# A change to a kernel

A Trainium2 kernel in raw Bass. Each change is traced through the code before it is run; then its result is given, and at the end why.

## The inputs

From the reference program:

~~~python
kernel_name = 'mk_adaln_d2_jaxref_r8_abd6d9'
~~~

The reference program's inputs, by name, type and shape:

~~~text
L0_attn_x: float32 [1, 1024, 256]
L0_attn_Wq: float32 [2048, 256]
L0_attn_Wk: float32 [512, 256]
L0_attn_Wv: float32 [512, 256]
L0_attn_Wo: float32 [256, 2048]
L0_attn_q_scale: float32 [128]
L0_attn_k_scale: float32 [128]
L0_ffn_w_gate: float32 [256, 64]
L0_ffn_w_shared_up: float32 [256, 128]
L0_ffn_w_shared_down: float32 [64, 256]
L0_ffn_w_up: float32 [64, 256, 64]
L0_ffn_w_down: float32 [64, 32, 256]
L0_c: float32 [1, 256]
L0_wmod: float32 [256, 1536]
L1_attn_log_A_diag: float32 [128]
L1_attn_B_mat: float32 [128, 256]
L1_attn_C_mat: float32 [256, 128]
L1_attn_D_vec: float32 [256]
L1_attn_ln_w: float32 [256]
L1_attn_ln_b: float32 [256]
L1_ffn_gate_weight: float32 [8, 256]
L1_ffn_gate_up_proj: float32 [8, 1024, 256]
L1_ffn_down_proj: float32 [8, 256, 512]
L1_c: float32 [1, 256]
L1_wmod: float32 [256, 1536]
~~~

## The kernel

This version passes the check below. Parts that the changes do not touch are left out, as marked.

~~~python
import concourse.bass as bass
from concourse import mybir
from contextlib import ExitStack
F32 = mybir.dt.float32
F32R = mybir.dt.float32r
BF16 = mybir.dt.bfloat16
I32 = mybir.dt.int32
U32 = mybir.dt.uint32
ALU = mybir.AluOpType
ACT = mybir.ActivationFunctionType
AX = mybir.AxisListType
P = 128
T, D = 1024, 256
NT = T // P
KC = D // P
NG, HPG, HD = 4, 4, 128
# ... lines 17 to 33 left out
NEWTON = 3
PHASES = 2 * NG
HEADS = PHASES * HPG
# ... lines 37 to 47 stand in the diff
NUNITS = 3
ROTATING = (4, 5, 7)
PV_BANK = 6
def step_of(n):
    m, qi = divmod(n, 4)
    return m, m // (2 * HPG), (m // HPG) % 2, m % HPG, qi
def blocks(n):
    m, g, c, h, qi = step_of(n)
    return 4 * c + qi + 1
def head_at(n, lag):
    m, r = divmod(n - lag, 4)
    return m if r == 0 and 0 <= m < HEADS else None
def prob_blocks_at(n):
    out = []
    for k, early in ((n - 3, False), (n - 2, True)):
        if not 0 <= k < STEPS:
            continue
        m, g, c, h, qi = step_of(k)
        for u in range((blocks(k) + 3) // 4):
            waits_a_step = c == 1 and qi == 0 and u == 1
# ... lines 68 to 72 left out
    for half in range(PHASES):
# ... lines 74 to 86 left out
    for half in range(PHASES):
# ... lines 88 to 92 left out
def bank_plan():
    order, at, groups, needed, first_unit, whole_head = [], {}, 0, {}, {}, {}
    for n in range(FIRST, LAST):
        row = at.setdefault(n, [])
        def take(kind, index, detail=None):
            row.append((kind, index, detail, len(order)))
            order.append((kind, index))
        for k, u, j0, nb in prob_blocks_at(n):
            take("p", groups, (k, u, j0, nb))
            groups += 1
            needed[k] = groups
            m = k // 4
            if u == 0:
                first_unit[m] = groups
# ... lines 107 to 119 stand in the diff
    base, free = [], []
    for m in range(HEADS):
        base.append(len(free))
        if (m // HPG) % 2:
            free += [NP * m + 1, NP * m + 3]
        else:
            free.append(NP * m + 3)
# ... lines 127 to 129 left out
def program(nc, x_d, w_attn_d, w_out_d, qk_scale_d, gate0_d, ffn0_d, c_d, wmod_d, const_d,
            ssm_vec_d, bmat_d, cmat_d, lnwb_d, gate1_d, gate_up_d, down1_d, out_d, wt0_d, rows1_d, pairs1_d):
    ctx = ExitStack()
    def sem(name):
        return ctx.enter_context(nc.semaphore(name))
    def keep(name, shape, dt=F32):
        return ctx.enter_context(nc.sbuf_tensor(name, shape, dt))
    with ctx:
        x = keep("x", [P, NT, D])
        ident = keep("ident", [P, P])
# ... lines 140 to 149 left out
        gates = keep("gates", [P, 4, D])
# ... lines 151 to 157 left out
        idle = keep("idle", [P, 1])
# ... lines 159 to 161 left out
        def stage(*specs):
            with ExitStack() as s:
                return [s.enter_context(nc.sbuf_tensor(name, shape, dt)) for name, shape, dt in specs]
        (hT_hi, hT_lo) = stage(("hT_hi", [P, KC, T], F32R), ("hT_lo", [P, KC, T], F32R))
        (xg, xgT, hidT, yo) = stage(
            ("xg", [P, NXG, D], F32), ("xgT", [P, 2, KC, SLOTS1], F32), ("hidT", [P, 2, H1 // P, SLOTS1], F32),
            ("yo", [P, NYO, D], F32))
        keep("under_hT", [P, 2 * KC * T])
        first_layer = ExitStack()
# ... lines 171 to 197 stand in the diff
        wdn = keep("wdn", [P, E1, H1 // P, D])
        hT_b = keep("hT_b", [P, KC, T])
# ... lines 200 to 242 left out
        ps = ctx.enter_context(nc.psum_tensor("ps", [P, 8, 512], F32))
        (setup_loaded, x_loaded, consts_ready, c_tanh, c_ready, mod_done, mod_ready, vec_step, ln_normed,
         ln_transposed, h_full, h_hi, h_lo, wqkv_raw_in, wqkv_high, wqkv_ready, wo_raw_in, wo_high, wo_ready,
# ... lines 246 to 258 stand in the diff
         z_transposed, stored) = [sem(n) for n in (
            "gate_loaded logits_done logits_exp shifted sel_ready counted wc_ready "
            "wc_transposed wT_ready wT_stored w_ready up_done tanh_done silu_done gated weighted "
            "hid_hi_done hid_lo_done down_done ssm_loaded a_step u_done scanned hc_done z_ready "
            "z_transposed stored").split()]
        w_raw_in = [sem(f"w_raw_in{b}") for b in range(NB)]
        wbc_in = [sem(f"wbc_in{b}") for b in range(NB)]
        w_high = sem("w_high")
        xg_in = [sem(f"xg_in{b}") for b in range(NXG)]
        yo_out = [sem(f"yo_out{b}") for b in range(NYO)]
        y_in = [sem(f"y_in{b}") for b in range(4)]
        (w1_loaded, rows_stored, chosen_ready, counted1, map_ready, mapped, slots_ready, owners_ready, xg_transposed,
         xgT_ready, gate_done, value_done, tanh1_done, fa1_done, hid1_done, hid_transposed, hidT_ready, expert_done,
         y_ready, y_summed) = [sem(n) for n in (
            "w1_loaded rows_stored chosen_ready counted1 map_ready mapped slots_ready owners_ready xg_transposed "
            "xgT_ready gate_done value_done tanh1_done fa1_done hid1_done hid_transposed hidT_ready expert_done "
            "y_ready y_summed").split()]
        w_scaled = sem("w_scaled")
        one_ready = sem("one_ready")
        first_mod_loaded = sem("first_mod_loaded")
        rest_mod_loaded = sem("rest_mod_loaded")
        mod1_loaded = sem("mod1_loaded")
        mod_copied = sem("mod_copied")
        banks_marked = sem("banks_marked")
# ... lines 283 to 288 stand in the diff
        def walk(eng, f, body, start=0):
            peel = FF[f]["peel"]
# ... lines 291 to 297 left out
        def _(sp):
            sp.dma_start(ccol[:], c_d).then_inc(setup_loaded, 16)
            sp.dma_start(const[:], const_d).then_inc(setup_loaded, 16)
            sp.dma_start(wmod[:, :, 0:2 * D], wmod_d[:, 0, :, 0:2 * D]).then_inc(first_mod_loaded, 16)
# ... lines 302 to 315 stand in the diff
                sp.dma_start(w_raw[:, low % NB, :], src[pos]).then_inc(w_raw_in[low % NB], 16)
            def load_combine(f, row, pos, low):
# ... lines 318 to 324 stand in the diff
            for kc in range(KC):
                sp.dma_start(wmod1[kc], wmod_d[:, 1, kc, :]).then_inc(mod1_loaded, 16)
            sp.dma_start(svec[:], ssm_vec_d).then_inc(ssm_loaded, 16)
            sp.dma_start(bT[:], bmat_d).then_inc(ssm_loaded, 16)
            sp.dma_start(cT[:], cmat_d).then_inc(ssm_loaded, 16)
            sp.dma_start(lnwb[:], lnwb_d.unsqueeze(0).to_broadcast([P, 2, D])).then_inc(ssm_loaded, 16)
            sp.dma_start(wgate1[:], gate1_d).then_inc(ssm_loaded, 16)
            sp.dma_start(wdn[:], down1_d).then_inc(w1_loaded, 16)
            sp.wait_ge(wT_ready, 1)
            sp.dma_start(wt0_d, wT[0:E0, :]).then_inc(wT_stored, 16)
            sp.wait_ge(wT_stored, 16)
# ... lines 336 to 341 left out
            sp.wait_ge(down_done, 2 * (1 + IT0))
            for e in range(E1):
                sp.dma_start(wgu[:, e, :], gate_up_d[:, e, :]).then_inc(w1_loaded, 16)
            rows1 = rows1_d.rearrange("(t p) d -> p t d", p=P)
            for hf in range(2):
                sp.wait_ge(ln_normed, 3 * NT + 4 * hf + 4)
                sp.dma_start(rows1[:, 4 * hf:4 * hf + 4, :], xn_b[:, 4 * hf:4 * hf + 4, :]).then_inc(rows_stored, 16)
            for b in range(NYO):
                sp.wait_ge(yo_out[b], 16 * len(range(b, NB1, NYO)))
# ... lines 351 to 356 left out
            for hf in range(2):
                sp.wait_ge(x_out, hf + 1)
                sp.dma_start(out_rows[:, 4 * hf:4 * hf + 4, :], x[:, 4 * hf:4 * hf + 4, :]).then_inc(stored, 16)
            sp.wait_ge(stored, 32)
        @block.gpsimd
        def _(pool):
            nc.gpsimd.memset(one[:], 1.0).then_inc(one_ready, 1)
            pool.wait_ge(one_ready, 1)
            def split(raw, hi, lo, raw_in, value, high, high_value, ready):
                pool.wait_ge(raw_in, value)
                nc.gpsimd.tensor_tensor(hi, raw, one[:].to_broadcast(list(raw.shape)) if len(raw.shape) == 2 else
                                        one[:].unsqueeze(2).to_broadcast(list(raw.shape)),
# ... lines 369 to 410 stand in the diff
                    b = low % NB
                    if low >= FF[f]["reuse"]:
# ... lines 413 to 415 left out
                    nc.gpsimd.tensor_tensor(down_rows, down_rows, gates[:, 2 * f + 1, :],
                                            ALU.mult).then_inc(w_scaled, 1)
                    pool.wait_ge(w_scaled, pos + (base + 1))
                    split(w_raw[:, b, :], w_hi[:, b, :], w_lo[:, b, :], w_raw_in[b],
# ... lines 420 to 425 left out
            nc.gpsimd.tensor_tensor(x_b[:], x[:], lnwb[:, 1:2, :].to_broadcast([P, NT, D]),
                                    ALU.add).then_inc(x_shifted, 1)
# ... lines 428 to 446 left out
        def _(act):
            act.dma_start(x[:], x_d.rearrange("(t p) d -> p t d", p=P)).then_inc(x_loaded, 16)
            act.wait_ge(setup_loaded, 48)
            nc.scalar.activation(cth[:], ccol[:], ACT.Tanh, scale=0.5).then_inc(c_tanh, 1)
# ... lines 451 to 456 left out
            nc.scalar.activation(iota[:], const[:, 3 * P:4 * P], ACT.Copy).then_inc(consts_ready, 1)
            def modulate(n, layer, col):
# ... lines 459 to 461 left out
                for hf in range(2):
                    for kc in range(KC):
# ... lines 464 to 466 left out
                        nc.scalar.activation(cols, ps[:, 4 + b, :], ACT.Identity,
                                             bias=modc[:, layer, col + kc:col + kc + 1],
                                             scale=opc[:, layer, col + 2 + kc:col + 3 + kc]
# ... lines 470 to 473 left out
                        nc.scalar.activation(hT_hi[:, kc, hf * 512:hf * 512 + 512], cols,
                                             ACT.Copy).then_inc(h_hi, 1)
            act.wait_ge(wqkv_raw_in, 16)
            nc.scalar.activation(wqkv_hi[:], wqkv_raw[:], ACT.Copy).then_inc(wqkv_high, 1)
            modulate(0, 0, 0)
            def probs_high(index, detail, place):
                k, u, j0, nb = detail
                m, g, c, h, qi = step_of(k)
                unit = UNIT_BASE[m] + u
                act.wait_ge(p_transposed, index + 1)
                if unit >= NUNITS:
                    act.wait_ge(pv_done, UNIT_FREE[unit - NUNITS])
                nc.scalar.activation(pT_hi[:, unit % NUNITS, 0:nb, qi * P:(qi + 1) * P],
                                     ps[:, ROTATING[place % 3], 0:nb * P].rearrange("p (j t) -> p j t", j=nb),
                                     ACT.Copy).then_inc(pT_hi_done, 1)
            def softmax_step(n):
# ... lines 490 to 498 stand in the diff
                                     accum_out=rsum[:, m % 2, qi:qi + 1]).then_inc(exp_done, 1)
            def keys_values(j, bank):
                act.wait_ge(kv_projected, j + 1)
                nc.scalar.activation(sqk[:], ps[:, bank, 0:HD], ACT.Square,
                                     accum_out=rs_in[:, 16 + j % 4:17 + j % 4]).then_inc(key_sums, 1)
                nc.scalar.activation(v_hi[:, j % 16, :], ps[:, bank, HD:2 * HD], ACT.Copy).then_inc(v_split, 1)
                act.wait_ge(key_sums, j + 1)
            def queries(j, bank):
                act.wait_ge(projected, j + 1)
                if j >= 1:
                    act.wait_ge(square_sums, j)
                nc.scalar.activation(sq[:], ps[:, bank, :], ACT.Square).then_inc(squares, 1)
                if j >= 2:
                    act.wait_ge(q_transposed, j - 1)
                nc.scalar.activation(q_f[:, j % 2, :], ps[:, bank, :], ACT.Copy).then_inc(q_copied, 1)
            def queries_high(j, bank):
                act.wait_ge(q_transposed, j + 1)
                t = j % NT
                nc.scalar.activation(qT_hi[:, :, t * P:(t + 1) * P],
                                     ps[:, bank, :].rearrange("p (h t) -> p h t", h=HPG),
                                     ACT.Copy, scale=qks[:, 0:1]).then_inc(qT_hi_done, 1)
            def keys_high(half, bank):
# ... lines 521 to 532 stand in the diff
                if 0 <= n < STEPS:
                    softmax_step(n)
                for kind, index, detail, place in BANK_AT[n]:
                    bank = ROTATING[place % 3]
                    if kind == "kv":
                        keys_values(index, bank)
                    elif kind == "q":
                        queries(index, bank)
                    elif kind == "qt":
# ... lines 542 to 555 stand in the diff
                    act.wait_ge(weighted, pos * 2 + (2 * (base - back) + hf + 1))
                    if 2 * (base + low - back) + hf - 1 > 0:
                        act.wait_ge(down_done, pos * 2 + (2 * (base - back) + hf - 1))
                    nc.scalar.activation(hid_hi[:, hf, :], fc[:, hf, :], ACT.Copy).then_inc(hid_hi_done, 1)
                def half_tanh(pos, low, hf):
# ... lines 561 to 563 left out
                    nc.scalar.activation(th[:, hf, :], ps[:, 4 + 2 * hf, :], ACT.Tanh,
                                         scale=0.5).then_inc(tanh_done, 1)
# ... lines 566 to 568 left out
                for b in (0, 3):
                    nc.scalar.activation(ps[:, b, :], x[:, 2 * b:2 * b + 2, :].rearrange("p r d -> p (r d)"),
                                         ACT.Copy).then_inc(x_in_sum, 1)
# ... lines 572 to 583 left out
            nc.scalar.activation(sig[:], ps[:, 0, :].rearrange("p (t e) -> p t e", t=NT), ACT.Exp,
                                 scale=-1.0).then_inc(logits_exp, 1)
# ... lines 586 to 590 left out
            nc.scalar.activation(a_disc[:], a_t[:], ACT.Exp, scale=-1.0).then_inc(a_step, 1)
# ... lines 592 to 594 left out
            def tokens_in(b):
# ... lines 596 to 598 left out
                for kc in range(KC):
                    nc.scalar.activation(xgT[:, b % 2, kc, :], ps[:, 0, kc * P:(kc + 1) * P], ACT.Identity,
                                         bias=modc[:, 1, 4 + kc:5 + kc],
                                         scale=opc[:, 1, 6 + kc:7 + kc]).then_inc(xgT_ready, 1)
            def hidden_in(b):
# ... lines 604 to 606 left out
                nc.scalar.activation(hidT[:, b % 2, :, :].rearrange("p c s -> p (c s)"), ps[:, 1, :],
                                     ACT.Copy).then_inc(hidT_ready, 1)
            tokens_in(0)
            for b in range(NB1 + 1):
                if b < NB1:
# ... lines 612 to 614 left out
                    nc.scalar.activation(th1[:, b % 2, :], ps[:, 4 + b % 2, :], ACT.Tanh,
                                         scale=0.5).then_inc(tanh1_done, 1)
# ... lines 617 to 621 left out
        def _(dve):
# ... lines 623 to 649 left out
            def normalise(src, dst, tiles):
                for t in tiles:
                    nc.vector.tensor_scalar(dst[:, t, :], src(t), mv[:, t, 0:1], rs_y[:, t:t + 1],
                                            ALU.subtract, ALU.mult).then_inc(ln_normed, 1)
# ... lines 654 to 659 left out
            def split_input(n):
                hT = hT_of[n]
                for hf in range(2):
                    for kc in range(KC):
                        dve.wait_ge(h_hi, 4 * min(n, 2) + 2 * hf + kc + 1)
                        s = slice(hf * 512, hf * 512 + 512)
                        nc.vector.tensor_tensor(hT_lo[:, kc, s], hT[:, kc, s], hT_hi[:, kc, s],
                                                ALU.subtract).then_inc(h_lo, 1)
# ... lines 668 to 672 left out
            nc.vector.tensor_copy(csb[:], csil[:].unsqueeze(2).to_broadcast([P, 4, P])).then_inc(c_ready, 1)
# ... lines 674 to 678 left out
            nc.vector.tensor_scalar(opc[:, 0, 0:4], ps[:, 0, 0:4], 1.0, None, ALU.add).then_inc(mod_ready, 1)
            split_input(0)
            dve.wait_ge(mod_done, 2)
            nc.vector.tensor_copy(modc[:, 0, 4:8], ps[:, 2, 0:4])
            nc.vector.tensor_scalar(opc[:, 0, 4:8], ps[:, 2, 0:4], 1.0, None, ALU.add)
# ... lines 684 to 689 stand in the diff
                ins.then_inc(qk_norm_step, 1)
                dve.wait_ge(qk_norm_step, norm_steps[0])
            def norm_part(half, part):
                v, y, t = rs_in[:, 0:20], rs_y[:, 0:20], rs_t[:, 0:20]
                if part == 0:
                    dve.wait_ge(key_sums, 4 * half + 4)
                    dve.wait_ge(square_sums, 4 * half + 4)
                    norm_link(nc.vector.tensor_scalar(v, v, 1.0 / HD, EPS_Q, ALU.mult, ALU.add))
# ... lines 698 to 703 left out
                else:
                    t0 = 4 * (half % 2)
                    norm_link(nc.vector.tensor_scalar(rqs[:, t0:t0 + 4, :].rearrange("p t h -> p (t h)"),
                                                      rs_y[:, 0:16], HD ** -0.5, None, ALU.mult))
            def row_bias(n):
                m, g, c, h, qi = step_of(n)
                w = blocks(n) * P
                pair = 2 * (n % 2)
# ... lines 712 to 723 stand in the diff
                unit = UNIT_BASE[m] + u
                dve.wait_ge(pT_hi_done, index + 1)
                dst = (slice(None), unit % NUNITS, slice(0, nb), slice(qi * P, (qi + 1) * P))
                nc.vector.tensor_tensor(pT_lo[dst],
                                        ps[:, ROTATING[place % 3], 0:nb * P].rearrange("p (j t) -> p j t", j=nb),
                                        pT_hi[dst], ALU.subtract).then_inc(pT_lo_done, 1)
            def keys_values(j, bank):
# ... lines 731 to 733 left out
                nc.vector.tensor_copy(k_f[:, j % 4, :], ps[:, bank, 0:HD]).then_inc(keys_copied, 1)
                nc.vector.tensor_tensor(v_lo[:, j % 16, :], ps[:, bank, HD:2 * HD], v_hi[:, j % 16, :],
                                        ALU.subtract).then_inc(kv_copied, 1)
            def query_sums(j):
                dve.wait_ge(squares, j + 1)
                nc.vector.reduce_sum(rs_in[:, HPG * (j % 4):HPG * (j % 4) + HPG],
                                     sq[:].rearrange("p (h d) -> p h d", d=HD), AX.X).then_inc(square_sums, 1)
            def queries_low(j, bank):
                dve.wait_ge(qT_hi_done, j + 1)
                t = j % NT
                nc.vector.scalar_tensor_tensor(
                    qT_lo[:, :, t * P:(t + 1) * P], ps[:, bank, :].rearrange("p (h t) -> p h t", h=HPG),
                    qks[:, 0:1], qT_hi[:, :, t * P:(t + 1) * P], ALU.mult, ALU.subtract).then_inc(qT_lo_done, 1)
            def keys_low(half, bank):
                dve.wait_ge(kT_hi_done, half + 1)
                nc.vector.scalar_tensor_tensor(kT_lo[:, half % 3, :], ps[:, bank, :], qks[:, 1:2],
# ... lines 750 to 777 stand in the diff
                        keys_values(index, bank)
                    elif kind == "q":
                        query_sums(index)
                    elif kind == "qt":
                        queries_low(index, bank)
                    elif kind == "kt":
                        keys_low(index, bank)
                    elif kind == "y":
                        add_output(index, bank)
                chain = norm_part_at(n)
# ... lines 788 to 794 stand in the diff
                nc.vector.tensor_copy(wT[0:width, :], ps[0:width, 1:3, :].rearrange("p b t -> p (b t)")
                                      ).then_inc(wT_ready, 1)
            def ffn(f, width):
                base, total, cused = FF[f]["base"], FF[f]["total"], FF[f]["cused"]
                def low_half(pos, hf, back):
                    dve.wait_ge(hid_hi_done, pos * 2 + (2 * (base - back) + hf + 1))
                    nc.vector.tensor_tensor(hid_lo[:, hf, :], fc[:, hf, :], hid_hi[:, hf, :],
                                            ALU.subtract).then_inc(hid_lo_done, 1)
                def gate_half(pos, hf):
                    k1 = 2 * base + hf + 1
                    dve.wait_ge(tanh_done, pos * 2 + k1)
                    nc.vector.scalar_tensor_tensor(fa[:, hf, :], th[:, hf, :], 1.0, ps[:, 4 + 2 * hf, :],
                                                   ALU.add, ALU.mult).then_inc(silu_done, 1)
# ... lines 808 to 810 left out
                def tile(pos, turn, low, gated_before=False):
                    buf = low % NB
                    for hf in range(2):
# ... lines 814 to 829 left out
                        elif low > 0:
# ... lines 831 to 835 left out
                nc.vector.tensor_copy(ps[:, 1:3, :], x[:, 2:6, :].rearrange("p (b r) d -> p b (r d)", b=2)
                                      ).then_inc(x_in_sum, 1)
# ... lines 838 to 844 stand in the diff
            split_input(1)
            dve.wait_ge(logits_exp, 1)
# ... lines 847 to 884 left out
            nc.vector.tensor_scalar(opd[:], svec[:, 1:1 + KC], 1.0, None, ALU.add).then_inc(gates1_ready, 1)
# ... lines 886 to 895 left out
            for hf in range(2):
                dve.wait_ge(u_done, hf + 1)
                nc.vector.tensor_tensor_scan(hs[:, hf * 512:hf * 512 + 512], a_disc[:].to_broadcast([P, 512]),
                                             ps[:, hf, :], 0.0 if hf == 0 else hs[:, 511:512], ALU.mult,
                                             ALU.add).then_inc(scanned, 1)
                dve.wait_ge(scanned, hf + 1)
            for hf in range(2):
                for mc in range(KC):
# ... lines 904 to 906 left out
                    nc.vector.scalar_tensor_tensor(zT[:, mc, s], hT_b[:, mc, s], opd[:, mc:mc + 1], ps[:, 4 + b, :],
                                                   ALU.mult, ALU.add).then_inc(z_ready, 1)
# ... lines 909 to 958 left out
            place = ws[:, :, 0:E1]
# ... lines 960 to 995 left out
            for b in range(NB1):
                dve.wait_ge(tanh1_done, b + 1)
                nc.vector.scalar_tensor_tensor(fa1[:, b % 2, :], th1[:, b % 2, :], 1.0, ps[:, 4 + b % 2, :],
                                               ALU.add, ALU.mult).then_inc(fa1_done, 1)
# ... lines 1000 to 1018 left out
        def _(pe):
            def three(out, w_hi_, w_lo_, m_hi, m_lo, start, stop):
                nc.tensor.matmul(out, w_hi_, m_hi, start=start, stop=False, skip_group_check=True)
                nc.tensor.matmul(out, w_hi_, m_lo, start=False, stop=False, skip_group_check=True)
                return nc.tensor.matmul(out, w_lo_, m_hi, start=False, stop=stop, skip_group_check=True)
# ... lines 1024 to 1060 left out
            def bank_free(place):
                if place < 3:
                    return
# ... lines 1064 to 1071 stand in the diff
                    pe.wait_ge(kv_copied, index + 1)
                elif kind == "q":
                    pe.wait_ge(q_copied, index + 1)
                elif kind == "qt":
                    pe.wait_ge(qT_lo_done, index + 1)
                else:
                    pe.wait_ge(kT_lo_done, index + 1)
            def project(out, t, cols):
                tok = slice(t * P, (t + 1) * P)
# ... lines 1081 to 1084 left out
            def scores(n):
                m, g, c, h, qi = step_of(n)
# ... lines 1087 to 1089 left out
                if h == 0:
                    pe.wait_ge(qT_lo_done, NT * g + 4 * c + qi + 1)
                    if qi == 0:
                        pe.wait_ge(kT_lo_done, 2 * g + c + 1)
                if n >= 2:
                    pe.wait_ge(exp_done, n - 1)
# ... lines 1096 to 1102 left out
            def transpose_probs(index, detail, place):
                k, u, j0, nb = detail
                bank_free(place)
                pe.wait_ge(exp_done, k + 1)
                for j in range(nb):
                    ins = nc.tensor.transpose(ps[:, ROTATING[place % 3], j * P:(j + 1) * P],
                                              prob[:, k % 3, (j0 + j) * P:(j0 + j + 1) * P], ident[:])
                ins.then_inc(p_transposed, 1)
            def weigh_values(m, r):
# ... lines 1112 to 1118 stand in the diff
                    t = (NT * g + j) % 16
                    ins = three(ps[:, PV_BANK, q0:512], v_hi[:, t, :], v_lo[:, t, :], pT_hi[:, u, j % 4, q0:512],
# ... lines 1121 to 1134 stand in the diff
                if 0 <= n < STEPS:
                    scores(n)
                for kind, index, detail, place in BANK_AT[n]:
                    if kind == "p":
                        transpose_probs(index, detail, place)
                for r in range(NP):
                    m = head_at(n, PVLAG + r)
                    if m is not None:
                        weigh_values(m, r)
                for kind, index, detail, place in BANK_AT[n]:
                    bank = ROTATING[place % 3]
                    if kind == "kv":
# ... lines 1147 to 1149 left out
                        project(ps[:, bank, 0:2 * HD], index % NT, slice(HPG * HD, QKV)).then_inc(kv_projected, 1)
                    elif kind == "q":
                        bank_free(place)
                        project(ps[:, bank, :], index % NT, slice(0, HPG * HD)).then_inc(projected, 1)
                    elif kind == "qt":
                        bank_free(place)
                        pe.wait_ge(q_copied, index + 1)
                        for h in range(HPG):
                            ins = nc.tensor.transpose(ps[:, bank, h * P:(h + 1) * P],
                                                      q_f[:, index % 2, h * HD:(h + 1) * HD], ident[:])
                        ins.then_inc(q_transposed, 1)
                    elif kind == "kt":
                        bank_free(place)
                        pe.wait_ge(k_normed, index + 1)
# ... lines 1164 to 1176 stand in the diff
            def router(gate, width, h_before):
                for t in range(NT):
                    if t % 4 == 0:
# ... lines 1180 to 1199 left out
            def ffn(f, combine):
                base, total = FF[f]["base"], FF[f]["total"]
                def up(pos, low, hf):
# ... lines 1203 to 1205 left out
                    tok = slice(hf * 512, hf * 512 + 512)
# ... lines 1207 to 1212 left out
                def down(pos, buf, hf, back):
                    pe.wait_ge(hid_lo_done, pos * 2 + (2 * (base - back) + hf + 1))
                    for t in range(4):
                        tile = 4 * hf + t
                        tok = slice(t * P, (t + 1) * P)
# ... lines 1218 to 1381 left out
    ins = {
        "x": a(L0_attn_x).reshape(T, D),
        "w_attn": np.stack(w_attn), "w_out": np.stack(w_out),
        "qk_scale": np.stack([a(L0_attn_q_scale), a(L0_attn_k_scale)], axis=1),
        "gate0": k_on_partitions(a(L0_ffn_w_gate)), "ffn0": np.stack(ffn0),
        "c": np.concatenate([a(L0_c).reshape(KC, P).T, a(L1_c).reshape(KC, P).T], axis=1),
# ... lines 1388 to 1395 left out
    ins = {k: np.ascontiguousarray(v) for k, v in ins.items()}
# ... lines 1397 to 1405 left out
~~~

## The check

Each version is built for the chip and then run in the instruction-level simulator with its race detector on. The run must end, and the outputs must be finite and agree with the reference within bounds. A version can fail by a data race, a semaphore race, a deadlock, NaN or inf, wrong values, a read of memory that it has not written, or a refusal by the build. The simulator fills memory that was never written with NaN and refuses most reads of bytes that still belong to an earlier tile. The race detector takes semaphore waits and drains, with what follows from them, as order. Queue order serves between TensorE's matmuls and transposes, except in the row-tile case below; on another engine it does not order a compute instruction's write after an earlier compute instruction's read, whatever the distance. It also counts as data races, when nothing orders them, two engines on one PSUM bank and 32-partition quadrant, reads included; two matmuls from different row tiles of one tiling mode into one bank and quadrant; and two Pool instructions in which different Q7 cores both read or both write the same 16 partitions, the cores being counted from each operand's start partition. A wait on an engine's compute instruction covers its earlier compute instructions. Most reads of SBUF or PSUM bytes last written under another tensor's name are refused, padding included.

## Change 1, to the kernel above

~~~diff
--- before.py
+++ after.py
@@ -37,11 +37,12 @@
 STEPS = HEADS * 4
 PHASE = 4 * HPG
 PVLAG = 6
-RLAG = 8
+RLAG = 6
 OLAG = 9
-YLAG = 23
+YLAG = 10
 FIRST = -12
-LAST = STEPS - PHASE + YLAG + 2
+LAST = STEPS - 4 + YLAG + 2
+Y_ADDS = 2 * HEADS
 PIECES = [[[0], [1], [2, 3]], [[0, 1, 2, 3], [4, 5], [6, 7]]]
 NP = 3
 NB = 3
@@ -107,13 +108,10 @@
             whole_head[m] = groups
         for kind, index in projection_at(n):
             take(kind, index)
-        m = head_at(n, RLAG)
-        if m is not None:
-            take("r", m)
         for half in range(2):
-            p, r = divmod(n - YLAG - half, PHASE)
-            if r == 0 and 0 <= p < PHASES:
-                take("y", 2 * p + half)
+            m = head_at(n, YLAG + half)
+            if m is not None:
+                take("y", 2 * m + half)
     return order, at, needed, first_unit, whole_head
 BANK_ORDER, BANK_AT, STEP_TRANSPOSED, FIRST_UNIT, WHOLE_HEAD = bank_plan()
 def unit_plan():
@@ -171,27 +169,27 @@
         def weights(name, shape, dt=F32):
             return first_layer.enter_context(nc.sbuf_tensor(name, shape, dt))
         wqkv_hi = weights("wqkv_hi", [P, KC, QKV], F32R)
-        wo_hi = weights("wo_hi", [P, HPG, D], F32R)
+        wo_hi = weights("wo_hi", [P, 2, HPG, D], F32R)
         (wqkv_raw,) = stage(("wqkv_raw", [P, KC, QKV], F32))
         (wqkv_lo,) = stage(("wqkv_lo", [P, KC, QKV], F32R))
         weights("under_wqkv", [P, KC, QKV])
-        (wo_raw,) = stage(("wo_raw", [P, HPG, D], F32))
-        (wo_lo,) = stage(("wo_lo", [P, HPG, D], F32R))
-        weights("under_wo", [P, HPG, D])
+        (wo_raw,) = stage(("wo_raw", [P, 2, HPG, D], F32))
+        (wo_lo,) = stage(("wo_lo", [P, 2, HPG, D], F32R))
+        weights("under_wo", [P, 2, HPG, D])
         hT_a, xn_a, wmod, const, gmag, gsgn, grow = stage(
             ("hT_a", [P, KC, T], F32), ("xn_a", [P, NT, D], F32),
             ("wmod", [P, KC, 6 * D], F32), ("const", [P, 4 * P + 1], F32),
             ("gmag", [P, 2, D], F32), ("gsgn", [P, 2, D], F32), ("grow", [P, 2, D], F32))
         (qT_hi, qT_lo, kT_hi, kT_lo, v_hi, v_lo, prob, pT_hi, pT_lo, oT_hi, oT_lo, q_f, k_f, sq, sqk,
-         r_sb, o_f, mx, negb, rsum, rinv, rqs) = stage(
+         mx, negb, rsum, rinv, rqs) = stage(
             ("qT_hi", [P, HPG, T], F32R), ("qT_lo", [P, HPG, T], F32R),
             ("kT_hi", [P, 3, 512], F32R), ("kT_lo", [P, 3, 512], F32R),
             ("v_hi", [P, 16, HD], F32R), ("v_lo", [P, 16, HD], F32R),
             ("prob", [P, 3, T], F32),
             ("pT_hi", [P, NUNITS, 4, 512], F32R), ("pT_lo", [P, NUNITS, 4, 512], F32R),
-            ("oT_hi", [P, HPG, 512], F32R), ("oT_lo", [P, HPG, 512], F32R),
+            ("oT_hi", [P, 2, 512], F32R), ("oT_lo", [P, 2, 512], F32R),
             ("q_f", [P, 2, HPG * HD], F32), ("k_f", [P, 4, HD], F32),
-            ("sq", [P, HPG * HD], F32), ("sqk", [P, HD], F32), ("r_sb", [P, 2, 512], F32), ("o_f", [P, 512], F32),
+            ("sq", [P, HPG * HD], F32), ("sqk", [P, HD], F32),
             ("mx", [P, 2], F32), ("negb", [P, 2], F32), ("rsum", [P, 2, 4], F32), ("rinv", [P, 2, 4], F32),
             ("rqs", [P, NT, HPG], F32))
         first_layer.close()
@@ -246,13 +244,13 @@
          projected, q_copied, kv_copied, squares, square_sums, v_split, q_transposed, qT_hi_done, qT_lo_done,
          qk_norm_step, k_normed, k_transposed, kT_hi_done, kT_lo_done, scored, row_max, bias_ready, exp_done,
          row_inv, prob_ready, p_transposed, pT_hi_done, pT_lo_done, pv_done, oT_hi_done, oT_lo_done, wo_done,
-         wo_scaled, y_added, kv_projected, key_sums, keys_copied, q_sums, r_spread, r_copied, o_normed) = [sem(n) for n in (
+         wo_scaled, y_added, kv_projected, key_sums, keys_copied, q_sums) = [sem(n) for n in (
             "setup_loaded x_loaded consts_ready c_tanh c_ready mod_done mod_ready vec_step ln_normed "
             "ln_transposed h_full h_hi h_lo wqkv_raw_in wqkv_high wqkv_ready wo_raw_in wo_high wo_ready "
             "projected q_copied kv_copied squares square_sums v_split q_transposed qT_hi_done qT_lo_done "
             "qk_norm_step k_normed k_transposed kT_hi_done kT_lo_done scored row_max bias_ready exp_done "
             "row_inv prob_ready p_transposed pT_hi_done pT_lo_done pv_done oT_hi_done oT_lo_done wo_done "
-            "wo_scaled y_added kv_projected key_sums keys_copied q_sums r_spread r_copied o_normed").split()]
+            "wo_scaled y_added kv_projected key_sums keys_copied q_sums").split()]
         (gate_loaded, logits_done, logits_exp, shifted, sel_ready, counted, wc_ready,
          wc_transposed, wT_ready, wT_stored, w_ready, up_done, tanh_done, silu_done, gated, weighted,
          hid_hi_done, hid_lo_done, down_done, ssm_loaded, a_step, u_done, scanned, hc_done, z_ready,
@@ -283,6 +281,7 @@
         x_in_sum = sem("x_in_sum")
         x_kept = sem("x_kept")
         gates1_ready = sem("gates1_ready")
+        gates0_ready = sem("gates0_ready")
         x_shifted = sem("x_shifted")
         x_out = sem("x_out")
         FF = [dict(total=1 + IT0, peel=1 + NB + (IT0 - NB) % NB, base=0, wused=(0,) * NB, cused=(-1,) + (0,) * (NB - 1), reuse=NB)]
@@ -302,14 +301,14 @@
             sp.dma_start(qks[:], qk_scale_d).then_inc(setup_loaded, 16)
             sp.dma_start(wqkv_raw[:], w_attn_d[0]).then_inc(wqkv_raw_in, 16)
             sp.dma_start(wmod[:, :, 2 * D:], wmod_d[:, 0, :, 2 * D:]).then_inc(rest_mod_loaded, 16)
-            sp.dma_start(wo_raw[:], w_out_d[0]).then_inc(wo_raw_in, 16)
-            for g in range(NG):
-                if g < NG - 1:
-                    sp.wait_ge(projected, g * NT + NT)
-                    sp.dma_start(wqkv_raw[:], w_attn_d[g + 1]).then_inc(wqkv_raw_in, 16)
-                if g > 0:
-                    sp.wait_ge(wo_done, g * 4)
-                    sp.dma_start(wo_raw[:], w_out_d[g]).then_inc(wo_raw_in, 16)
+            for g in range(2):
+                sp.dma_start(wo_raw[:, g, :, :], w_out_d[g]).then_inc(wo_raw_in, 16)
+            for g in range(NG - 1):
+                sp.wait_ge(projected, g * NT + NT)
+                sp.dma_start(wqkv_raw[:], w_attn_d[g + 1]).then_inc(wqkv_raw_in, 16)
+                if 1 <= g:
+                    sp.wait_ge(wo_done, Y_ADDS // NG * g)
+                    sp.dma_start(wo_raw[:, (g + 1) % 2, :, :], w_out_d[g + 1]).then_inc(wo_raw_in, 16)
             def load_weights(f, src, pos, low):
                 if low >= FF[f]["reuse"]:
                     sp.wait_ge(w_ready, pos + (FF[f]["base"] - NB + 1))
@@ -318,7 +317,7 @@
                 if low >= FF[f]["reuse"]:
                     sp.wait_ge(weighted, pos * 2 + 2 * (FF[f]["base"] - NB + 1))
                 sp.dma_start(wbc[:, low % NB, :], row).then_inc(wbc_in[low % NB], 16)
-            sp.wait_ge(y_added, 4 * NG)
+            sp.wait_ge(y_added, Y_ADDS)
             sp.dma_start(wgate[:], gate0_d).then_inc(gate_loaded, 16)
             for pos in range(NB):
                 load_weights(0, ffn0_d, pos, pos)
@@ -369,42 +368,31 @@
                                         ALU.mult).then_inc(high, 1)
                 pool.wait_ge(high, high_value)
                 nc.gpsimd.tensor_tensor(lo, raw, hi, ALU.subtract).then_inc(ready, 1)
-            def outputs_low(m):
-                pool.wait_ge(oT_hi_done, m + 1)
-                nc.gpsimd.tensor_tensor(oT_lo[:, m % HPG, :], o_f[:], oT_hi[:, m % HPG, :],
-                                        ALU.subtract).then_inc(oT_lo_done, 1)
             def normalise_keys(half):
                 pool.wait_ge(keys_copied, 4 * half + 4)
                 pool.wait_ge(qk_norm_step, half * NORM_STEPS + NORM_STEPS - 1)
                 nc.gpsimd.tensor_tensor(k_f[:], k_f[:], rs_y[:, 16:20].unsqueeze(2).to_broadcast([P, 4, HD]),
                                         ALU.mult).then_inc(k_normed, 1)
             def output_weights(g):
+                raw = wo_raw[:, g % 2, :, :]
                 pool.wait_ge(wo_raw_in, 16 * g + 16)
-                nc.gpsimd.tensor_tensor(wo_raw[:], wo_raw[:], gates[:, 0:1, :].to_broadcast([P, HPG, D]),
+                nc.gpsimd.tensor_tensor(raw, raw, gates[:, 0:1, :].to_broadcast([P, HPG, D]),
                                         ALU.mult).then_inc(wo_scaled, 1)
                 pool.wait_ge(wo_scaled, g + 1)
-                split(wo_raw[:], wo_hi[:], wo_lo[:], wo_raw_in, 16 * g + 16, wo_high, g + 1, wo_ready)
+                split(raw, wo_hi[:, g % 2, :, :], wo_lo[:, g % 2, :, :], wo_raw_in, 16 * g + 16, wo_high, g + 1,
+                      wo_ready)
             pool.wait_ge(wqkv_high, 1)
             pool.wait_ge(ln_normed, NT)
             nc.gpsimd.tensor_tensor(wqkv_lo[:], wqkv_raw[:], wqkv_hi[:], ALU.subtract).then_inc(wqkv_ready, 1)
             normalise_keys(0)
+            pool.wait_ge(gates0_ready, 1)
+            output_weights(0)
             for g in range(NG):
-                for m in range(2 * HPG * g - 2, 2 * HPG * g):
-                    if m >= 0:
-                        outputs_low(m)
                 normalise_keys(2 * g + 1)
-                outputs_low(2 * HPG * g)
                 if g < NG - 1:
                     split(wqkv_raw[:], wqkv_hi[:], wqkv_lo[:], wqkv_raw_in, 16 * g + 32, wqkv_high, g + 2, wqkv_ready)
-                outputs_low(2 * HPG * g + 1)
-                output_weights(g)
-                for m in range(2 * HPG * g + 2, 2 * HPG * g + 5):
-                    outputs_low(m)
-                if g < NG - 1:
+                    output_weights(g + 1)
                     normalise_keys(2 * g + 2)
-                outputs_low(2 * HPG * g + 5)
-            outputs_low(HEADS - 2)
-            outputs_low(HEADS - 1)
             def ffn_weights(f):
                 base, wused = FF[f]["base"], FF[f]["wused"]
                 def tile(pos, turn, low):
@@ -490,9 +478,13 @@
                 m, g, c, h, qi = step_of(n)
                 w = blocks(n) * P
                 pair = 2 * (n % 2)
-                act.wait_ge(bias_ready, n + 1)
+                i = n % 2
+                act.wait_ge(row_max, n + 1)
+                nc.scalar.activation(negb[:, i:i + 1], mx[:, i:i + 1], ACT.Copy,
+                                     scale=rqs[:, 4 * c + qi, h:h + 1]).then_inc(bias_ready, 1)
                 if n >= 3:
                     act.wait_ge(p_transposed, STEP_TRANSPOSED[n - 3])
+                act.wait_ge(bias_ready, n + 1)
                 nc.scalar.activation(prob[:, n % 3, 0:w],
                                      ps[:, pair:pair + 2, :].rearrange("p b k -> p (b k)")[:, 0:w], ACT.Exp,
                                      bias=negb[:, n % 2:n % 2 + 1], scale=rqs[:, 4 * c + qi, h:h + 1],
@@ -521,12 +513,15 @@
                 act.wait_ge(k_transposed, half + 1)
                 nc.scalar.activation(kT_hi[:, half % 3, :], ps[:, bank, :], ACT.Copy,
                                      scale=qks[:, 1:2]).then_inc(kT_hi_done, 1)
-            def spread_sums(m, bank):
-                act.wait_ge(r_spread, m + 1)
+            def outputs_high(m):
+                act.wait_ge(pv_done, NP * (m + 1))
                 if m >= 2:
-                    act.wait_ge(o_normed, m - 1)
-                nc.scalar.activation(r_sb[:, m % 2, :], ps[:, bank, :], ACT.Copy).then_inc(r_copied, 1)
+                    act.wait_ge(wo_done, 2 * (m - 1))
+                nc.scalar.activation(oT_hi[:, m % 2, :], ps[:, PV_BANK, :], ACT.Copy).then_inc(oT_hi_done, 1)
             for n in range(FIRST, LAST):
+                m = head_at(n, OLAG)
+                if m is not None:
+                    outputs_high(m)
                 for kind, index, detail, place in BANK_AT[n]:
                     if kind == "p":
                         probs_high(index, detail, place)
@@ -542,14 +537,6 @@
                         queries_high(index, bank)
                     elif kind == "kt":
                         keys_high(index, bank)
-                    elif kind == "r":
-                        spread_sums(index, bank)
-                m = head_at(n, OLAG)
-                if m is not None:
-                    act.wait_ge(o_normed, m + 1)
-                    if m >= HPG and m % HPG == 0:
-                        act.wait_ge(wo_done, 2 * (m // HPG))
-                    nc.scalar.activation(oT_hi[:, m % HPG, :], o_f[:], ACT.Copy).then_inc(oT_hi_done, 1)
             def ffn(f):
                 base, total = FF[f]["base"], FF[f]["total"]
                 def high(pos, low, hf, back):
@@ -684,6 +671,7 @@
             nc.vector.tensor_copy(grow[:], ps[:, 1, :].rearrange("p (r d) -> p r d", r=2)).then_inc(mod_copied, 1)
             dve.wait_ge(mod_copied, 1)
             signed_gates(grow[:], gsgn[:], gmag[:], 0)
+            nc.vector.memset(idle[:], 0.0).then_inc(gates0_ready, 1)
             norm_steps = [0]
             def norm_link(ins):
                 norm_steps[0] += 1
@@ -712,12 +700,7 @@
                 i = n % 2
                 dve.wait_ge(scored, n + 1)
                 nc.vector.reduce_max(mx[:, i:i + 1], ps[:, pair:pair + 2, :].rearrange("p b k -> p (b k)")[:, 0:w],
-                                     AX.X).then_inc(row_max, 1)
-                dve.wait_ge(row_max, n + 1)
-                if n >= 2:
-                    dve.wait_ge(exp_done, n - 1)
-                nc.vector.tensor_scalar(negb[:, i:i + 1], mx[:, i:i + 1], rqs[:, 4 * c + qi, h:h + 1], -1.0,
-                                        ALU.mult, ALU.mult).then_inc(bias_ready, 1)
+                                     AX.X, negate=True).then_inc(row_max, 1)
             def probs_low(index, detail, place):
                 k, u, j0, nb = detail
                 m, g, c, h, qi = step_of(k)
@@ -750,28 +733,28 @@
                                                kT_hi[:, half % 3, :], ALU.mult, ALU.subtract).then_inc(kT_lo_done, 1)
             def add_output(y, bank):
                 dve.wait_ge(wo_done, y + 1)
-                t0 = 2 * (y % 4)
-                nc.vector.tensor_tensor(x[:, t0:t0 + 2, :], x[:, t0:t0 + 2, :],
-                                        ps[:, bank, :].rearrange("p (r d) -> p r d", r=2), ALU.add).then_inc(y_added, 1)
+                m, half = divmod(y, 2)
+                for r in range(2):
+                    qi = 2 * half + r
+                    t = 4 * ((m // HPG) % 2) + qi
+                    ins = nc.vector.scalar_tensor_tensor(x[:, t, :], ps[:, bank, r * D:(r + 1) * D],
+                                                         rinv[:, m % 2, qi:qi + 1], x[:, t, :], ALU.mult, ALU.add)
+                ins.then_inc(y_added, 1)
             for n in range(FIRST, LAST):
                 if 0 <= n < STEPS:
                     row_bias(n)
+                m = head_at(n, OLAG)
+                if m is not None:
+                    dve.wait_ge(oT_hi_done, m + 1)
+                    nc.vector.tensor_tensor(oT_lo[:, m % 2, :], ps[:, PV_BANK, :], oT_hi[:, m % 2, :],
+                                            ALU.subtract).then_inc(oT_lo_done, 1)
                 for kind, index, detail, place in BANK_AT[n]:
                     if kind == "p":
                         probs_low(index, detail, place)
                 m = head_at(n, RLAG - 2)
                 if m is not None:
                     dve.wait_ge(exp_done, 4 * m + 4)
-                    if m >= 2:
-                        dve.wait_ge(r_spread, m - 1)
                     nc.vector.reciprocal(rinv[:, m % 2, :], rsum[:, m % 2, :]).then_inc(row_inv, 1)
-                m = head_at(n, OLAG)
-                if m is not None:
-                    dve.wait_ge(pv_done, NP * (m + 1))
-                    dve.wait_ge(r_copied, m + 1)
-                    if m >= 1:
-                        dve.wait_ge(oT_lo_done, m)
-                    nc.vector.tensor_tensor(o_f[:], ps[:, PV_BANK, :], r_sb[:, m % 2, :], ALU.mult).then_inc(o_normed, 1)
                 for kind, index, detail, place in BANK_AT[n]:
                     bank = ROTATING[place % 3]
                     if kind == "kv":
@@ -788,7 +771,7 @@
                 if chain is not None:
                     norm_part(*chain)
                 if n == STEPS + 1:
-                    dve.wait_ge(y_added, 4 * NG - 2)
+                    dve.wait_ge(y_added, Y_ADDS - 2 * HPG)
                     row_stats(lambda t: x[:, t, :], range(4), link)
             def store_combine(f, width):
                 dve.wait_ge(wc_transposed, f + 1)
@@ -838,7 +821,7 @@
                 tile(0, 0, 0, gated_before=True)
                 walk(dve, f, tile, start=1)
                 low_half(total - 1, 1, 0)
-            dve.wait_ge(y_added, 4 * NG)
+            dve.wait_ge(y_added, Y_ADDS)
             normalise(lambda t: x[:, t, :], xn_of[1], range(4))
             row_stats(lambda t: x[:, t, :], range(4, NT), link)
             normalise(lambda t: x[:, t, :], xn_of[1], range(4, NT))
@@ -1064,8 +1047,6 @@
                 kind, index = BANK_ORDER[place - 3]
                 if kind == "p":
                     pe.wait_ge(pT_lo_done, index + 1)
-                elif kind == "r":
-                    pe.wait_ge(r_copied, index + 1)
                 elif kind == "y":
                     pe.wait_ge(y_added, index + 1)
                 elif kind == "kv":
@@ -1112,7 +1093,7 @@
                 g, c = m // (2 * HPG), (m // HPG) % 2
                 pe.wait_ge(pT_lo_done, FIRST_UNIT[m] if r == 0 else WHOLE_HEAD[m])
                 if r == 0 and m >= 1:
-                    pe.wait_ge(o_normed, m)
+                    pe.wait_ge(oT_lo_done, m)
                 for j in PIECES[c][r]:
                     q0 = max(0, j - 4 * c) * P
                     u = (UNIT_BASE[m] + j // 4) % NUNITS
@@ -1121,14 +1102,15 @@
                                 pT_lo[:, u, j % 4, q0:512], j == 0, j == 4 * c + 3)
                 ins.then_inc(pv_done, 1)
             def output_rows(y, bank):
-                g, p = y // 4, y // 2
-                pe.wait_ge(wo_ready, g + 1)
-                for h in range(HPG):
-                    pe.wait_ge(oT_lo_done, HPG * p + h + 1)
-                    for t in range(2):
-                        tok = slice((2 * (y % 2) + t) * P, (2 * (y % 2) + t + 1) * P)
-                        ins = three(ps[:, bank, t * D:(t + 1) * D], oT_hi[:, h, tok], oT_lo[:, h, tok],
-                                    wo_hi[:, h, :], wo_lo[:, h, :], h == 0 and t == 0, h == HPG - 1)
+                m, half = divmod(y, 2)
+                g, h = m // (2 * HPG), m % HPG
+                if m % (2 * HPG) == 0:
+                    pe.wait_ge(wo_ready, g + 1)
+                pe.wait_ge(oT_lo_done, m + 1)
+                for t in range(2):
+                    tok = slice((2 * half + t) * P, (2 * half + t + 1) * P)
+                    ins = three(ps[:, bank, t * D:(t + 1) * D], oT_hi[:, m % 2, tok], oT_lo[:, m % 2, tok],
+                                wo_hi[:, g % 2, h, :], wo_lo[:, g % 2, h, :], t == 0, True)
                 ins.then_inc(wo_done, 1)
             pe.wait_ge(wqkv_ready, 1)
             for n in range(FIRST, LAST):
@@ -1164,13 +1146,6 @@
                         for i in range(4):
                             ins = nc.tensor.transpose(ps[:, bank, i * P:(i + 1) * P], k_f[:, i, :], ident[:])
                         ins.then_inc(k_transposed, 1)
-                    elif kind == "r":
-                        bank_free(place)
-                        pe.wait_ge(row_inv, index + 1)
-                        for qi in range(4):
-                            ins = nc.tensor.transpose(ps[:, bank, qi * P:(qi + 1) * P],
-                                                      rinv[:, index % 2, qi:qi + 1].to_broadcast([P, P]), ident[:])
-                        ins.then_inc(r_spread, 1)
                     elif kind == "y":
                         bank_free(place)
                         output_rows(index, bank)
~~~

### Trace

1. The diff in order.
- Constants: RLAG 8 to 6, YLAG 23 to 10, LAST extended, Y_ADDS = 64.
- `bank_plan`: kind "r" goes, and "y" is taken twice per head, at steps 4m+10 and 4m+11.
- Buffers: `wo_hi`, `wo_raw`, `wo_lo` get two slots; `oT_hi`, `oT_lo` shrink to two; `r_sb`, `o_f` go.
- Semaphores: `r_spread`, `r_copied`, `o_normed` go; `gates0_ready` is new.
- SP: two `wo_raw` loads up front, later loads gated on `wo_done`; the `y_added` total changes.
- Pool: `outputs_low` goes; `output_weights` is slotted and issued earlier.
- ACT: `negb` is computed here; `outputs_high` reads PSUM bank 6.
- DVE: a `memset` of `idle`, a negated `reduce_max`, `oT_lo` from bank 6, a scaled `add_output`, and fewer waits around `rinv`.
- PE: per-head `output_rows`, and `weigh_values` waits on `oT_lo_done`.

2. Arithmetic. Row normalisation moves behind the output product. For head m, `add_output` adds PSUM times `rinv[:, m % 2, qi]` to `x[:, t, :]`, with t = 4c + qi. For y=0: m=0, half=0, tiles 0 and 1. For y=63: m=31, half=1, tiles 6 and 7. Each token row has its own sum, so scaling after the product is equivalent. In0 is PSUM while in1 and the scalar are SBUF, so there is one PSUM tensor input. This is legal.

3. Bias. `reduce_max(... negate=True)` yields minus the maximum. ACT multiplies by `rqs` and waits `bias_ready, n + 1` before Exp. For `mx` slot reuse at n=2, DVE waits `scored` 3, PE `scores(2)` waited `exp_done` 1, and that Exp follows the slot's previous reader. `negb` slot reuse passes the same chain through `row_max`. Both close.

4. Bank 6. The last piece of head 0 is weighed at step 8. `outputs_high(0)` at step 9 waits `pv_done` 3, DVE waits `oT_hi_done` 1, and PE for head 1, r=0, at step 10 waits `oT_lo_done` 1. ACT, DVE and PE therefore touch the bank in turn. This closes.

5. oT slots. Head 2 overwrites slot 0 after `wo_done, 2 * (m - 1)` = 2, which is y=0 and y=1. The last head, 31, waits 60, which is heads 0 to 29. `oT_lo` follows `oT_hi` by its wait. No cycle shows: those products are issued at PE steps 10 and 11, before step 17, where head 2 is handled.

6. `output_rows` uses start only at t==0. By the Trainium skill's PSUM page, the first start clears the written bits of the whole bank in the written quadrants, so the t==1 columns are overwritten by their first matmul and then accumulated. `stop=True` changes nothing in the bits. Values are right.

7. x accumulation. Head 0 adds tiles 0 and 1 at step 10 and head 1 adds them again at step 14. DVE waits `wo_done` 3 there. PE issued that product after `oT_lo_done` 2, an increment of a DVE instruction at step 13, later than the step 10 add. A wait on it covers the earlier add. This closes.

8. The `wo_raw` loads. SP now runs `for g in range(2):` with `sp.dma_start(wo_raw[:, g, :, :], w_out_d[g]).then_inc(wo_raw_in, 16)`. Nothing stands between the two DMAs. Pool calls `output_weights(0)`, whose wait is `pool.wait_ge(wo_raw_in, 16 * g + 16)`, so 16. Can increments of the second DMA help meet it? Each transfer posts up to 16 increments from independent engines. The Trainium skill's DMA page states that two DMAs in flight on one semaphore can pass the first threshold through the second's early completions, and that completion is not FIFO per issuing engine.

9. Does another wait close it? Before `output_weights(0)` Pool waits `one_ready`, `wqkv_high`, `ln_normed`, `keys_copied`, `qk_norm_step` and `gates0_ready`. `wqkv_high` derives from `wqkv_raw_in`, a DMA issued before both. `gates0_ready` follows the gate computation; the printed part of that chain holds no wait on `wo_raw_in`, and nothing else printed waits for either load. The wait inside `split` repeats 16. So value 16 can be reached by a mix of both transfers, and Pool then reads `wo_raw` slot 0 with nothing proving it landed. Before the change one load was issued, and the next followed `wo_done`, so each threshold had one source. The suspicion stands.

10. Later loads. `output_weights(1)` waits 32, the total of both, which is sound. At g=1 SP waits `wo_done` 16 (heads 0 to 7) and loads w_out 2 to slot 0, total 48. At g=2 it waits 32 and loads slot 1, total 64. These have one source each, and the old slot readers are covered through `wo_ready` and `wo_done`.

11. `rinv` slot reuse. `add_output(2m+1)` reads at step 4m+11, and the reciprocal of head m+2 writes the slot at 4m+12 with only `exp_done, 4 * m + 4` of its own head. The Exp it awaits is of step 4m+11, whose `row_max` was issued before the add. The `y_added` wait on PE comes three bank places later. For a c=0 head at most two probability groups stand in that step, so `probs_low` does not bring that wait in. DVE queue order does not serve a write after a read here. A norm chain may cover some heads, but nothing printed covers all. This is a second, later fault.

12. Space. `wo_*` grows 4 KiB per partition for each doubled buffer, partly sharing addresses, while `r_sb`, `o_f` and half of `oT_*` go. The total cannot be formed from the printed parts.

13. Weighing. The `wo_raw_in` wait of 16 occurs before any head finishes and is ambiguous by construction; the `rinv` overwrite arises first around step 12. The forecast is a semaphore race on `wo_raw_in`, met first, with the `rinv` data race behind it.

Verdict before the run: it fails with a semaphore race (chance of passing: 8 in 100).

### Result

The version failed with a semaphore race.

~~~text
SemaphoreRace: Pool (I-200) waits for semaphore $116 wo_raw_in >= 16, which can be met by SP (I-58) (incremented it to 16) and also by SP (I-59) (incremented it to 32): on hardware the wait may pass after either.
~~~

## Trying a fix

Steps 8 and 9 found it: I-58 and I-59 are SP's two `wo_raw` loads, and `output_weights(0)` waits for 16 on Pool. The second load needs a wait for the first. Step 11's slip, the `rinv` overwrite after an unordered read, needs `y_added` of head m-2.

~~~diff
--- before.py
+++ after.py
@@ -303,4 +303,6 @@
             sp.dma_start(wmod[:, :, 2 * D:], wmod_d[:, 0, :, 2 * D:]).then_inc(rest_mod_loaded, 16)
             for g in range(2):
+                if g > 0:
+                    sp.wait_ge(wo_raw_in, 16 * g)
                 sp.dma_start(wo_raw[:, g, :, :], w_out_d[g]).then_inc(wo_raw_in, 16)
             for g in range(NG - 1):
@@ -755,4 +757,6 @@
                 if m is not None:
                     dve.wait_ge(exp_done, 4 * m + 4)
+                    if m >= 2:
+                        dve.wait_ge(y_added, 2 * (m - 1))
                     nc.vector.reciprocal(rinv[:, m % 2, :], rsum[:, m % 2, :]).then_inc(row_inv, 1)
                 for kind, index, detail, place in BANK_AT[n]:
~~~

The second load now starts after the first load's 16 increments, so Pool's wait for 16 has one source. Head m's reciprocal at step 4m+4 waits for 2m-2 adds, the last issued at step 4m+3, so it cannot wait on itself. Both waits look only backwards and take no space. The risk left is in left-out lines: other uses of `idle`, and orders that the removed waits supplied. Chance of passing: 77 in 100.

The patched version passed the check.

The run confirms the two hunks together; the patched version was not run on a chip. The hunk before the reciprocal was not tested alone, and no message named `rinv`, so its need rests on the printed code. The patch cures the shared count by ordering the loads. It gives up the overlap of the two initial `wo_raw` loads and keeps both slots and the per-head products.

## Why change 1 failed

The rule comes from the Trainium skill's DMA page: the engines of a transfer finish independently, so two DMAs in flight on one semaphore can fill each other's count. An increment that a wait did not count is safe once it is ordered after that wait or after the increments it counted.

Before the change a single load was issued at first, and the next was held behind `sp.wait_ge(wo_done, g * 4)`. On a chip Pool may scale and split part of slot 0 before it has landed; the page reports stale partitions on trn2 in this pattern.

The trace in hindsight. Steps 8 and 9 decided it. Step 1 is wrong in "LAST extended": STEPS is 128, so LAST goes from 128 - 16 + 23 + 2 = 137 to 128 - 4 + 10 + 2 = 136.

Step 10's "one source each" holds, although the step did not show that Pool has passed its wait for 32 before the third load. The printed code shows it: `wo_done` 16 comes at PE step 39, after `scores(32)` waited for `kT_lo_done` 3. That goes back through `k_normed` 3 to `normalise_keys(2)`, which Pool issues after `output_weights(1)`. The fourth load is covered in the same way by `kT_lo_done` 5.

Step 9 also leans on a partly printed gate chain, which the result settles. Step 11's `rinv` overwrite is not settled by the message or by the passing run. The patched version does not have it: `dve.wait_ge(y_added, 2 * (m - 1))` stands before the reciprocal, with value 2 for head 2.

To carry over. When a change double-buffers a load but keeps one counting semaphore, and the consumer waits for less than the total of the loads in flight, check that each later DMA is issued only after the earlier load's full count has arrived, or after the consumer has passed its wait for that count. Separate destination slots do not separate their completion increments.
